# Layer-1 attention: PSUM banks regrouped, with three score banks and the max and output transposes moved into the projection banks

A Trainium2 kernel in raw Bass, reviewed for correctness before it was run.

## The reference

~~~python
import numpy as np
import jax
import jax.numpy as jnp
def _softmax(x, axis=-1):
    return jax.nn.softmax(x, axis=axis)
def _gelu(x):
    return jax.nn.gelu(x, approximate=True)
def _silu(x):
    return jax.nn.silu(x)
def _sigmoid(x):
    return jax.nn.sigmoid(x)
def _layernorm(x, axis=-1, eps=1e-05):
    m = jnp.mean(x, axis=axis, keepdims=True)
    v = jnp.var(x, axis=axis, keepdims=True)
    return (x - m) / jnp.sqrt(v + eps)
def _scatter_add(tgt, idx, src, axis=0):
    return tgt.at[idx].add(src)
def _segment_sum(src, seg, n):
    return jax.ops.segment_sum(src, seg, n)
kernel_name = 'mk_recurrent_d2_jaxref_r4_da5a5f'
def setup_inputs(seed: int=0):
    np.random.seed(seed)
    _w = jnp.asarray
    def _L0_attn_setup():
        import jax, jax.numpy as jnp
        import numpy as np
        HEADS = 16
        DIM_HEAD = 64
        B, T, C = (4, 512, 256)
        def apply_rope(x):
            d = x.shape[-1]
            seq_len = x.shape[1]
            inv_freq = 1.0 / 10000.0 ** (jnp.arange(0, d, 2, dtype=jnp.float32) / d)
            pos = jnp.arange(seq_len, dtype=jnp.float32)
            ang = pos[:, None] * inv_freq[None, :]
            sin = jnp.sin(ang)[None]
            cos = jnp.cos(ang)[None]
            x1, x2 = (x[..., 0::2], x[..., 1::2])
            rot = jnp.stack([x1 * cos - x2 * sin, x1 * sin + x2 * cos], axis=-1)
            return rot.reshape(x.shape)
        key = jax.random.key(seed)
        ks = jax.random.split(key, 6)
        inner = HEADS * DIM_HEAD
        w = 0.02
        return {'x': jax.random.normal(ks[0], (B, T, C), dtype=jnp.float32), 'Wq': jax.random.normal(ks[1], (C, inner), dtype=jnp.float32) * w, 'Wk': jax.random.normal(ks[2], (C, inner), dtype=jnp.float32) * w, 'Wv': jax.random.normal(ks[3], (C, inner), dtype=jnp.float32) * w, 'Wo': jax.random.normal(ks[4], (inner, C), dtype=jnp.float32) * w, 'bo': jnp.zeros((C,), dtype=jnp.float32)}
    _L0_attn_in = _L0_attn_setup()
    def _L0_ffn_setup():
        import jax, jax.numpy as jnp
        import numpy as np
        DIM = 256
        HIDDEN = 768
        SCALE = 1.0 / 127.0
        def _dequant(w_int, dtype):
            return w_int.astype(dtype) * jnp.asarray(SCALE, dtype)
        key = jax.random.key(seed)
        k_x, k_g, k_u, k_d = jax.random.split(key, 4)
        x = jax.random.normal(k_x, (4, 512, DIM), dtype=jnp.float32)
        w_gate = jax.random.randint(k_g, (HIDDEN, DIM), -127, 128, dtype=jnp.int32)
        w_up = jax.random.randint(k_u, (HIDDEN, DIM), -127, 128, dtype=jnp.int32)
        w_down = jax.random.randint(k_d, (DIM, HIDDEN), -127, 128, dtype=jnp.int32)
        return {'x': x, 'w_gate': w_gate, 'w_up': w_up, 'w_down': w_down}
    _L0_ffn_in = _L0_ffn_setup()
    def _L1_attn_setup():
        import jax, jax.numpy as jnp
        import numpy as np
        EMBED_DIM = 256
        NUM_HEADS = 16
        HEAD_DIM = EMBED_DIM // NUM_HEADS
        key = jax.random.key(seed)
        ks = jax.random.split(key, 9)
        s = 1.0 / np.sqrt(EMBED_DIM)
        mk = lambda k: jax.random.uniform(k, (EMBED_DIM, EMBED_DIM), jnp.float32, -s, s)
        bk = lambda k: jax.random.uniform(k, (EMBED_DIM,), jnp.float32, -s, s)
        return {'input_tensor': jax.random.normal(ks[0], (4, 512, EMBED_DIM), jnp.float32), 'wq': mk(ks[1]), 'bq': bk(ks[2]), 'wk': mk(ks[3]), 'bk_': bk(ks[4]), 'wv': mk(ks[5]), 'bv': bk(ks[6]), 'wo': mk(ks[7]), 'bo': bk(ks[8])}
    _L1_attn_in = _L1_attn_setup()
    def _L1_ffn_setup():
        import jax, jax.numpy as jnp
        import numpy as np
        D_MODEL = 256
        D_FF = 704
        N_EXPERTS = 8
        key = jax.random.key(seed)
        k_in, k1, k2, k3 = jax.random.split(key, 4)
        scale = 0.02
        inputs = jax.random.normal(k_in, (4, N_EXPERTS * 512, D_MODEL), dtype=jnp.float32)
        w1 = jax.random.normal(k1, (N_EXPERTS, D_MODEL, D_FF), dtype=jnp.float32) * scale
        w3 = jax.random.normal(k3, (N_EXPERTS, D_MODEL, D_FF), dtype=jnp.float32) * scale
        w2 = jax.random.normal(k2, (N_EXPERTS, D_FF, D_MODEL), dtype=jnp.float32) * scale
        return {'inputs': inputs, 'w1': w1, 'w3': w3, 'w2': w2}
    _L1_ffn_in = _L1_ffn_setup()
    _d = {'L0_attn_x': _L0_attn_in['x'], 'L0_attn_Wq': _L0_attn_in['Wq'], 'L0_attn_Wk': _L0_attn_in['Wk'], 'L0_attn_Wv': _L0_attn_in['Wv'], 'L0_attn_Wo': _L0_attn_in['Wo'], 'L0_attn_bo': _L0_attn_in['bo'], 'L0_ffn_w_gate': _L0_ffn_in['w_gate'], 'L0_ffn_w_up': _L0_ffn_in['w_up'], 'L0_ffn_w_down': _L0_ffn_in['w_down'], 'L1_attn_wq': _L1_attn_in['wq'], 'L1_attn_bq': _L1_attn_in['bq'], 'L1_attn_wk': _L1_attn_in['wk'], 'L1_attn_bk_': _L1_attn_in['bk_'], 'L1_attn_wv': _L1_attn_in['wv'], 'L1_attn_bv': _L1_attn_in['bv'], 'L1_attn_wo': _L1_attn_in['wo'], 'L1_attn_bo': _L1_attn_in['bo'], 'L1_ffn_w1': _L1_ffn_in['w1'], 'L1_ffn_w3': _L1_ffn_in['w3'], 'L1_ffn_w2': _L1_ffn_in['w2']}
    _x0 = _d['L0_attn_x']
    _d['L0_attn_x'] = jax.random.normal(jax.random.fold_in(jax.random.key(seed), 1), (8, 512, 256), dtype=_x0.dtype)
    del _x0
    return _d
def reference(L0_attn_x, L0_attn_Wq, L0_attn_Wk, L0_attn_Wv, L0_attn_Wo, L0_attn_bo, L0_ffn_w_gate, L0_ffn_w_up, L0_ffn_w_down, L1_attn_wq, L1_attn_bq, L1_attn_wk, L1_attn_bk_, L1_attn_wv, L1_attn_bv, L1_attn_wo, L1_attn_bo, L1_ffn_w1, L1_ffn_w3, L1_ffn_w2):
    def _L0_attn_ref(x, Wq, Wk, Wv, Wo, bo):
        import jax, jax.numpy as jnp
        import numpy as np
        HEADS = 16
        DIM_HEAD = 64
        B, T, C = (4, 512, 256)
        def apply_rope(x):
            d = x.shape[-1]
            seq_len = x.shape[1]
            inv_freq = 1.0 / 10000.0 ** (jnp.arange(0, d, 2, dtype=jnp.float32) / d)
            pos = jnp.arange(seq_len, dtype=jnp.float32)
            ang = pos[:, None] * inv_freq[None, :]
            sin = jnp.sin(ang)[None]
            cos = jnp.cos(ang)[None]
            x1, x2 = (x[..., 0::2], x[..., 1::2])
            rot = jnp.stack([x1 * cos - x2 * sin, x1 * sin + x2 * cos], axis=-1)
            return rot.reshape(x.shape)
        b, t, c = x.shape
        h, d = (HEADS, DIM_HEAD)
        scale = d ** (-0.5)
        def split_heads(z):
            return z.reshape(b, t, h, d).transpose(0, 2, 1, 3).reshape(b * h, t, d)
        q = split_heads(x @ Wq)
        k = split_heads(x @ Wk)
        v = split_heads(x @ Wv)
        q = apply_rope(q)
        k = apply_rope(k)
        sim = jnp.einsum('bid,bjd->bij', q, k) * scale
        causal = jnp.tril(jnp.ones((t, t), dtype=bool))
        sim = jnp.where(causal[None], sim, -jnp.inf)
        attn = jax.nn.softmax(sim, axis=-1)
        out = jnp.einsum('bij,bjd->bid', attn, v)
        out = out.reshape(b, h, t, d).transpose(0, 2, 1, 3).reshape(b, t, h * d)
        return out @ Wo + bo
    def _L0_ffn_ref(x, w_gate, w_up, w_down):
        import jax, jax.numpy as jnp
        import numpy as np
        DIM = 256
        HIDDEN = 768
        SCALE = 1.0 / 127.0
        def _dequant(w_int, dtype):
            return w_int.astype(dtype) * jnp.asarray(SCALE, dtype)
        wg = _dequant(w_gate, x.dtype)
        wu = _dequant(w_up, x.dtype)
        wd = _dequant(w_down, x.dtype)
        gate = jnp.einsum('bsd,hd->bsh', x, wg)
        up = jnp.einsum('bsd,hd->bsh', x, wu)
        h = jax.nn.silu(gate) * up
        return jnp.einsum('bsh,dh->bsd', h, wd)
    def _L1_attn_ref(input_tensor, wq, bq, wk, bk_, wv, bv, wo, bo):
        import jax, jax.numpy as jnp
        import numpy as np
        EMBED_DIM = 256
        NUM_HEADS = 16
        HEAD_DIM = EMBED_DIM // NUM_HEADS
        B, S, E = input_tensor.shape
        H, D = (NUM_HEADS, HEAD_DIM)
        q = input_tensor @ wq.T + bq
        k = input_tensor @ wk.T + bk_
        v = input_tensor @ wv.T + bv
        q = q.reshape(B, S, H, D).transpose(0, 2, 1, 3)
        k = k.reshape(B, S, H, D).transpose(0, 2, 1, 3)
        v = v.reshape(B, S, H, D).transpose(0, 2, 1, 3)
        scores = jnp.einsum('bhsd,bhtd->bhst', q, k) / jnp.sqrt(jnp.float32(D))
        attn = jax.nn.softmax(scores, axis=-1)
        out = jnp.einsum('bhst,bhtd->bhsd', attn, v)
        out = out.transpose(0, 2, 1, 3).reshape(B, S, E)
        return out @ wo.T + bo
    def _L1_ffn_ref(inputs, w1, w3, w2):
        import jax, jax.numpy as jnp
        import numpy as np
        D_MODEL = 256
        D_FF = 704
        N_EXPERTS = 8
        B, T, D = inputs.shape
        E = w1.shape[0]
        C = T // E
        x = inputs.reshape(B, E, C, D)
        gate = jnp.einsum('becd,edf->becf', x, w1)
        up = jnp.einsum('becd,edf->becf', x, w3)
        h = jax.nn.silu(gate) * up
        out = jnp.einsum('becf,efd->becd', h, w2)
        return out.reshape(B, T, D)
    x = L0_attn_x
    xn = _layernorm(x, axis=-1)
    s = _L0_attn_ref(xn, L0_attn_Wq, L0_attn_Wk, L0_attn_Wv, L0_attn_Wo, L0_attn_bo)
    g = _silu(_L0_ffn_ref(xn, L0_ffn_w_gate, L0_ffn_w_up, L0_ffn_w_down))
    x = x + s * g
    xn = _layernorm(x, axis=-1)
    s = _L1_attn_ref(xn, L1_attn_wq, L1_attn_bq, L1_attn_wk, L1_attn_bk_, L1_attn_wv, L1_attn_bv, L1_attn_wo, L1_attn_bo)
    g = _silu(_L1_ffn_ref(xn, L1_ffn_w1, L1_ffn_w3, L1_ffn_w2))
    x = x + s * g
    return x
_drawn_inputs = setup_inputs
def setup_inputs(seed=0):
    import zlib
    import numpy as np
    out = dict(_drawn_inputs(seed))
    spreads = {'L0_attn_bo': (0.0, 0.1)}
    factors = {'L1_attn_wq': 8.0,
     'L1_attn_bq': 8.0,
     'L1_attn_wk': 8.0,
     'L1_attn_wv': 8.0,
     'L1_attn_bv': 8.0,
     'L1_attn_wo': 8.0,
     'L1_attn_bo': 32.319,
     'L1_ffn_w1': 8.0,
     'L1_ffn_w3': 8.0,
     'L1_ffn_w2': 8.0,
     'L1_attn_bk_': 8.0}
    for name, (base, spread) in spreads.items():
        noise = np.random.default_rng([zlib.crc32(name.encode()), seed]).standard_normal(out[name].shape)
        drawn = base * np.exp(spread * noise) if base else spread * noise
        out[name] = jnp.asarray(drawn.astype(out[name].dtype))
    for name, factor in factors.items():
        out[name] = (out[name] * factor).astype(out[name].dtype)
    return out
~~~

## The kernel before

This version passed the check below.

Parts that the change does not touch are left out, as marked.

~~~python
from contextlib import ExitStack
import numpy as np
import concourse.bass as bass
from concourse import mybir
from concourse.alu_op_type import AluOpType as ALU
ACT = mybir.ActivationFunctionType
AXX = mybir.AxisListType.X
F32 = mybir.dt.float32
F32R = mybir.dt.float32r
BF16 = mybir.dt.bfloat16
I32 = mybir.dt.int32
P = 128
B, T, C = 8, 512, 256
NT = T // P
NC = C // P
EPS = 1e-5
H0, D0 = 16, 64
NP0 = H0 // 2
PC0 = 6 * D0
F0 = 768
NF0 = F0 // P
DEQ = 1.0 / 127.0
# ... lines 23 to 30 left out
CE = T // E1
SOFF = [0, 128, 384, 768]
PTOFF = [0, 512, 1024, 896]
NEG = -1.0e30
# ... lines 35 to 41 left out
class Mem:
    def __init__(self, nc, ctx):
        self.nc, self.ctx = nc, ctx
    def sb(self, name, shape, dt=F32):
        return self.ctx.enter_context(self.nc.sbuf_tensor(name, shape, dt))
    def ps(self, name, shape, dt=F32):
        return self.ctx.enter_context(self.nc.psum_tensor(name, shape, dt))
    def sem(self, name):
        return self.ctx.enter_context(self.nc.semaphore(name))
def setup_constants(nc, m, c):
# ... lines 52 to 55 left out
    with nc.Block() as block:
        @block.gpsimd
        def _(pool):
            pool.memset(c.ident[:], 0.0).then_inc(set_done, 1)
            pool.memset(c.identb[:], 0.0).then_inc(set_done, 1)
            pool.memset(c.maskb[:], 0.0).then_inc(set_done, 1)
# ... lines 62 to 68 left out
def load_layer0(nc, m, c, io):
# ... lines 70 to 80 left out
    with ExitStack() as ctx:
# ... lines 82 to 107 left out
        with nc.Block() as block:
# ... lines 109 to 123 left out
            def _(act):
                for i in range(NC):
# ... lines 126 to 128 left out
                    act.mul(o[:, :, 0:2 * D0], v[:, :, 0:2 * D0], 1.0 / 8.0).then_inc(hi_done, 1)
                    act.copy(o[:, :, 2 * D0:], v[:, :, 2 * D0:]).then_inc(hi_done, 1)
                act.wait_ge(wo_in, 16)
                act.copy(c.wo_hi[:], wo_raw[:]).then_inc(hi_done, 1)
                act.wait_ge(wg_in, 16)
                act.copy(flat(c.wg), wg_int[:]).then_inc(int_cast, 1)
                act.wait_ge(wu_in, 16)
                act.copy(flat(c.wu), wu_int[:]).then_inc(int_cast, 1)
                act.wait_ge(aggr_done, B * NT)
                act.wait_ge(eps_set, 1)
                act.activation(dev[:], aggr[:, :, 1], ACT.Sqrt, bias=eps[:]).then_inc(dev_done, 1)
                act.wait_ge(wd_in, 16)
                act.copy(flat(c.wd), wd_int[:]).then_inc(int_cast, 1)
                act.wait_ge(int_cast, 3)
            @block.vector
# ... lines 144 to 168 left out
def layer0(nc, m, c, io):
    with ExitStack() as ctx:
# ... lines 171 to 235 left out
        SLOT = (3, 0, 3, 0)
        FOUR = (3, 0, 1, 2)
        HALF = (slice(0, D0), slice(D0, 2 * D0))
# ... lines 239 to 242 left out
        with nc.Block() as block:
# ... lines 244 to 271 left out
            def _(pe):
# ... lines 273 to 277 left out
                def gate_up(b):
                    for f in range(NF0):
                        for j, wt in enumerate((c.wg, c.wu)):
                            bank = (3 + 2 * f + j) % 4
                            if f < 2:
                                pe.wait_ge(so_done, NT * b + 2 * f + j + 1)
                                if f == 0:
                                    pe.wait_ge(rope_mult, NT * NP0 * b + 3 + j)
# ... lines 286 to 319 left out
                def scores(n, h):
                    pe.wait_ge(k_stacked[h], 32 * n + 32)
                    for i in range(NT):
# ... lines 323 to 329 left out
                        for m in (i - 1, i) if i % 2 else ():
                            bank, at = score(m)
                            pe.matmul(sc[:, bank, at + m * P:at + (m + 1) * P], c.identb[:], c.maskb[:],
                                      start=False, stop=(m > 0)).then_inc(s_done, 1)
                def turn_p(n, h, j):
                    if j == 2 - 2 * h:
# ... lines 336 to 343 left out
                def weigh(n, hp):
# ... lines 345 to 352 left out
                    mm.then_inc(av_done, 1)
                def pair(b, hp, slot="project", turn=True, first=False):
                    n = b * NP0 + hp
                    if first:
# ... lines 357 to 472 left out
            def _(act):
                def exps(n, h, tiles=range(NT)):
                    for i in tiles:
                        act.wait_ge(max_done, 8 * n + 4 * h + (2, 2, 3, 4)[i])
                        bank, at = score(i)
                        act.activation(pr[:, h, SOFF[i]:SOFF[i] + (i + 1) * P], sc[:, bank, at:at + (i + 1) * P], ACT.Exp,
                                       bias=nmax[:, h, i:i + 1], accum_out=rsum[:, h, i:i + 1]).then_inc(exp_done, 1)
                def turn_x(b):
                    for k in range(NC):
                        act.wait_ge(xn_turned, NC * b + k + 1)
                        act.copy(xt_hi[:, k, :], w[:, SLOT[k], :]).then_inc(xt_hi_done, 1)
                def take_v(n, hp, i, bank):
                    act.wait_ge(proj_done, NT * n + i + 1)
                    act.copy(v_ring[:, hp % 4 * NT + i, :], w[:, bank, 4 * D0:PC0]).then_inc(v_done, 1)
                def take_qk(n, h, banks=w):
                    own, other = HALF[h], HALF[1 - h]
                    act.wait_ge(qk_turned, 2 * n + 2)
                    act.copy(qs[own, h, :], banks[own, 1, :]).then_inc(stack_hi, 1)
                    act.wait_ge(qk_turned, 2 * n + 3)
                    act.copy(k1[own, h, :], banks[own, 2, :]).then_inc(stack_hi, 1)
                def take_o(n, hp):
                    act.wait_ge(av_done, n + 2)
                    act.copy(ho_hi[:, bass.ds(hp, 1), :].rearrange("p o t -> p (o t)"), po[:, :]).then_inc(o_hi_done, 1)
                def take_p(n):
                    for turn, (bank, at, width) in enumerate(((3, 1024, 256), (1, 0, 512), (2, 512, 512))):
                        act.wait_ge(p_turned, 6 * n + turn + 1)
                        act.copy(pt[:, 0, at:at + width], w[:, bank, 0:width]).then_inc(pt_a_copied, 1)
                def pair(b, hp, slot="project", turn=True, first=False):
                    n = b * NP0 + hp
                    ahead = (n + 2, hp + 2) if slot == "project" else (n + 1, 0)
# ... lines 503 to 521 left out
                def row(b, last=False):
                    n = b * NP0
                    for f in range(NF0 + 1):
# ... lines 525 to 529 left out
                        if f > 0:
                            act.wait_ge(hid_done, NF0 * b + f)
                            act.copy(ho_hi[:, f - 1, :], hid[:, (f - 1) % 2, :]).then_inc(hid_hi_done, 1)
                    take_qk(n, 0, sc)
                    for i in range(2):
# ... lines 535 to 539 left out
                    for i in range(NT):
                        act.wait_ge(down_done, NT * b + i + 1)
                        act.copy(gate[:, i, :], w[:, FOUR[i], 0:C]).then_inc(g_done, 1)
                    pair(b, 0, first=True)
                    for hp in range(1, NP0 - 2):
# ... lines 545 to 549 left out
                    act.activation(gate[:], gate[:], ACT.Silu, scale=DEQ).then_inc(gate_done, 1)
                act.copy(nmax[:, 0, 0:1], c.ident[:, 0:1]).then_inc(exp_done, 4)
                turn_x(0)
                for i in range(NT):
# ... lines 554 to 557 left out
            def _(dve):
# ... lines 559 to 568 left out
                def maxima(n, h):
                    for i in range(NT):
                        bank, at = score(i)
                        dve.wait_ge(s_done, 8 * n + 4 * h + (2, 2, 3, 4)[i])
                        dve.tensor_reduce(nmax[:, h, i:i + 1], sc[:, bank, at:at + (i + 1) * P], AXX, ALU.max,
                                          negate=True).then_inc(max_done, 1)
                def take_p(n):
                    for j, (at, width) in enumerate(((0, 512), (512, 512), (1024, 256))):
# ... lines 577 to 597 left out
                def take_o(n, hp):
                    dve.wait_ge(o_hi_done, n + 1)
                    at = bass.ds(hp, 1)
                    dve.tensor_tensor(ho_lo[:, at, :].rearrange("p o t -> p (o t)"), po[:, :],
                                      ho_hi[:, at, :].bitcast(F32).rearrange("p o t -> p (o t)"), ALU.subtract).then_inc(o_lo_done, 1)
                def pair(b, hp, slot="project", turn=True, first=False):
                    n = b * NP0 + hp
                    ahead = n + 2 if slot == "project" else n + 1
# ... lines 606 to 628 left out
                def row(b, first=False, last=False):
# ... lines 630 to 659 left out
                    for i in range(NT):
                        dve.wait_ge(wo_done, NT * b + i + 1)
                        if i > 1:
                            dve.wait_ge(mul_done, NT * b + i - 1)
                            dve.wait_ge(x1_ready, NT * b + i - 1)
                        dve.tensor_tensor(so[:, i % 2, :], w[:, FOUR[i], 0:C], c.bo[:], ALU.add).then_inc(so_done, 1)
                norm(0)
                turn_x(0)
# ... lines 668 to 675 left out
            def _(pool):
# ... lines 677 to 699 left out
                def row(b, last=False):
# ... lines 701 to 708 left out
                    for i in range(NT):
                        pool.wait_ge(so_done, NT * b + i + 5)
                        pool.wait_ge(gate_done, b + 1)
                        pool.tensor_tensor(so[:, i % 2, :], so[:, i % 2, :], gate[:, i, :], ALU.mult).then_inc(mul_done, 1)
# ... lines 713 to 738 left out
def rest_z(dve, c, n, s, src):
    dve.wait_ge(c.zt_hi_done, 2 * n + s + 1)
    dve.scalar_tensor_tensor(out=c.zt[:, 1, s, :], in0=src, scalar=c.bz[:, 2 * s + n % 2:2 * s + n % 2 + 1],
                             in1=c.zt[:, 0, s, :].bitcast(F32), op0=ALU.add, op1=ALU.subtract).then_inc(c.zt_lo_done, 1)
def store_z(sp, c, io, n):
    for s, parts in enumerate(((0, 1, 0), (0, 0, 1))):
        sp.wait_ge(c.zt_hi_done, 2 * n + s + 1)
        sp.wait_ge(c.zt_lo_done, 2 * n + s + 1)
        for r, part in enumerate(parts):
            sp.dma_start(io.z1[n % 2, s, :, r], c.zt[:, part, s, :].bitcast(F32)).then_inc(c.z_stored, 16)
def experts(nc, c, io):
    with ExitStack() as ctx:
# ... lines 751 to 759 left out
        SPLIT = 3
# ... lines 761 to 811 left out
        with nc.Block() as block:
# ... lines 813 to 862 left out
            def _(pool):
                pool.memset(c.sel[2 * S3:P], 0.0).then_inc(sel_set, 1)
                pool.wait_ge(sel_set, 1)
                for row in (0, 2):
# ... lines 867 to 876 left out
            def _(act):
                def split(e, u, part):
                    if part == 0:
                        act.wait_ge(down_done, NT * (e - 1))
                    if part < 2:
                        act.wait_ge(w13_in, 48 * e + 48)
                        act.copy((w1h, w3h)[part][u][:], (r1, r3)[part][:]).then_inc(hi13, 1)
                    else:
                        act.wait_ge(w2_in, 48 * e + 48)
                        act.copy(w2h[u][:], r2[:]).then_inc(hi2, 1)
                def split_attention(part):
                    if part == 0:
# ... lines 889 to 891 left out
                    elif part == 1:
                        act.copy(c.w1h0[:, :, C:], r1[:, :, C:]).then_inc(a_hi_done, 1)
                    else:
                        act.copy(c.w2h0[:, 0:NC, :], r2[:, 0:NC, :]).then_inc(a_hi_done, 1)
                def ffn(e, u, last=False):
                    for f in range(NF1 + 1):
# ... lines 898 to 903 left out
                        if f > 0:
                            act.wait_ge(hid_done, NF1 * e + f)
                            part = rows_of(f - 1)
                            act.copy(hh[part, f - 1, :], hid[part, (f - 1) % 2, :]).then_inc(hid_hi_done, 1)
                        if f in (1, 3, 5):
                            if last:
# ... lines 910 to 923 left out
                def turned_hi(b):
                    for k in range(NC):
                        act.wait_ge(xn_turned, NC * b + k + 1)
                        act.copy(c.xt1_hi[:, k, b * T:(b + 1) * T], dn[:, b % 2 * NC + k, :]).then_inc(xt_hi_done, 1)
                act.wait_ge(aggr_done, B * NT)
                act.wait_ge(eps_set, 1)
                act.activation(dev[:], aggr[:, :, 1], ACT.Sqrt, bias=eps[:]).then_inc(dev_done, 1)
                act.wait_ge(rstd_done, 2)
                for b in range(B):
# ... lines 933 to 941 left out
                    if b == SPLIT:
                        act.wait_ge(w13_in, 48)
                        act.copy(w1h[0][:], r1[:]).then_inc(hi13, 1)
                        act.copy(w3h[0][:], r3[:]).then_inc(hi13, 1)
                turned_hi(B - 1)
                act.wait_ge(w2_in, 48)
                act.copy(w2h[0][:], r2[:]).then_inc(hi2, 1)
                for e in range(E1):
                    ffn(e, e % 2, last=e == E1 - 1)
# ... lines 951 to 1024 left out
            def _(pe):
                def tokens(xt, k, e):
                    return xt[:, k, :].rearrange("p (b e k) -> p b e k", b=B, e=E1)[:, :, bass.ds(e, 1), :].rearrange("p b o k -> p b (o k)")
                def ffn(e, u, last=False):
# ... lines 1029 to 1066 left out
                    for i in range(NT):
                        a = hh[:, f, i * P:(i + 1) * P]
                        pe.matmul(dn[:, i, 0:C], a, w2h[u][:, f, :], start=False, stop=False)
                        pe.matmul(dn[:, i, 0:C], a, w2l[u][:, f, :], start=False, stop=True).then_inc(down_done, 1)
                for b in range(B):
                    pe.wait_ge(xn_act, NT // 2 * (b + 1))
# ... lines 1073 to 1083 left out
def attention1(nc, c, io):
    HG = H1 // NG1
    with ExitStack() as ctx:
        t = Mem(nc, ctx)
        wq_hi, wq_lo, wo_hi, wo_lo = c.w1h0, c.w1l0, c.w2h0, c.w2l0
        bv, bo, sel = c.bv1, c.bo1, c.sel
        xs_hi, xs_lo = (t.sb(n, [P, 2, NC, T], F32R) for n in ("xs_hi", "xs_lo"))
        x1 = t.sb("x1_sb", [P, NT, C])
        g1 = t.sb("g1_sb", [P, NT, C])
        vn = t.sb("vn", [P, NT, C])
        qb = t.sb("qb", [P, NG1, 2, T], F32R)
        kb = t.sb("kb", [P, NG1, HG, T], F32R)
        vs = t.sb("vs", [P, NT, H1, 2 * D1])
        pt = t.sb("pt1", [P, 2, HG, NT, T])
        nm = t.sb("nm", [P, 2, NT, HG])
        sn = t.sb("sn", [P, NT, 4, 2 * D1], F32R)
        ou = t.sb("ou", [P, T])
        inv = t.sb("inv", [P, NT, HG, 1])
        on = t.sb("on", [P, NT, C])
        ot_hi, ot_lo = (t.sb(n, [P, NC, T], F32R) for n in ("ot_hi", "ot_lo"))
        so = t.sb("so1", [P, 2, C])
        ps = t.ps("ps", [P, 2, 512])
        pst = t.ps("pst", [P, 2, 512])
        po = t.ps("po1", [P, 512])
        pn = t.ps("pn", [P, 512])
        w = t.ps("w1a", [P, 2, 512])
        sn_hi_done = t.sem("a_sn_hi_done")
        xs_in = [t.sem(f"a_xs_in{r}") for r in range(2)]
        xg_in = t.sem("a_xg_in")
        x_stored = t.sem("a_x_stored")
        x_done = t.sem("a_x_done")
        zs_set = t.sem("a_zs_set")
        sel_copied = t.sem("a_sel_copied")
        vs_set = t.sem("a_vs_set")
        kz_dve = t.sem("a_kz_dve")
        kz_pool = t.sem("a_kz_pool")
        vp_done = t.sem("a_vp_done")
        vn_done = t.sem("a_vn_done")
        stack_in = [t.sem(f"a_stack_in{g}") for g in range(NG1)]
        s_done = t.sem("a_s_done")
        max_done = t.sem("a_max_done")
        sn_done = t.sem("a_sn_done")
        n_turned = t.sem("a_n_turned")
        n_dve = t.sem("a_n_dve")
        n_act = t.sem("a_n_act")
        st_done = t.sem("a_st_done")
        exp_done = t.sem("a_exp_done")
        vs_done = t.sem("a_vs_done")
        av_done = t.sem("a_av_done")
        ou_done = t.sem("a_ou_done")
        o_turned = t.sem("a_o_turned")
        inv_done = t.sem("a_inv_done")
        on_done = t.sem("a_on_done")
        on_turned = t.sem("a_on_turned")
        ot_hi_done = t.sem("a_ot_hi_done")
        ot_lo_done = t.sem("a_ot_lo_done")
        out_done = t.sem("a_out_done")
        so_done = t.sem("a_so_done")
        mul_done = t.sem("a_mul_done")
        Z_PE, Z_ACT, Z_DVE = ((0, 2), (2, 0)), ((0, 3), (2, 1)), ((1, 1), (2, 2))
        V_PE, V_DVE = ((1, 0), (1, 3), (2, 1), (2, 3)), ((1, 1), (2, 0), (2, 2), (3, 0))
        O_PE, O_DVE = ((0, 2), (1, 1), (2, 0), (2, 3)), ((0, 3), (1, 2), (2, 1), (3, 0))
        with nc.Block() as block:
            @block.sync
            def _(sp):
                def load_xs(b):
                    sp.dma_start(xs_hi[:, b % 2].bitcast(F32), io.xt1_hi[:, :, bass.ds(b * T, T)]).then_inc(xs_in[b % 2], 16)
                    sp.dma_start(xs_lo[:, b % 2].bitcast(F32), io.xt1_lo[:, :, bass.ds(b * T, T)]).then_inc(xs_in[b % 2], 16)
                def load_xg(b):
                    for dst, src in ((x1, io.x1), (g1, io.gate1)):
                        sp.dma_start(dst[:], src[bass.ds(b, 1)].rearrange("o (t p) c -> p (o t) c", p=P)).then_inc(xg_in, 16)
                def store(b):
                    sp.wait_ge(x_done, NT * b + NT + 2)
                    sp.dma_start(io.out[bass.ds(b, 1)].rearrange("o (t p) c -> p (o t) c", p=P), x1[:]).then_inc(x_stored, 16)
                    sp.wait_ge(x_stored, 16 * b + 16)
                def load_stacks(q):
                    n, g = q // 2, q % NG1
                    sp.wait_ge(c.z_stored, 96 * n + 96)
                    if q < NG1:
                        sp.wait_ge(kz_pool, g + 1)
                    else:
                        sp.wait_ge(st_done, 16 * (q - NG1) + 16)
                    heads = slice(g % 2 * HG * D1, (g % 2 + 1) * HG * D1)
                    zq, zk = (io.z1[n % 2, s, heads].rearrange("(a e d) r t -> e (d r) a t", e=2, d=D1) for s in range(2))
                    for e in range(2):
                        rows = slice(e * S3, (e + 1) * S3)
                        sp.dma_start(qb[rows, g].bitcast(F32), zq[e]).then_inc(stack_in[g], 16)
                        sp.dma_start(kb[rows, g].rearrange("p (a e) t -> p e a t", e=2)[:, e].bitcast(F32), zk[e]).then_inc(stack_in[g], 16)
                def store_half(b, u):
                    if b > 0:
# ... lines 1174 to 1201 left out
            def _(pool):
                pool.sem_inc(x_done, 2)
                pool.memset(kb[0:2 * S3, 0, HG // 2:HG].bitcast(F32), 0.0).then_inc(kz_pool, 1)
                for g in range(1, NG1):
                    pool.memset(kb[0:2 * S3, g].bitcast(F32), 0.0).then_inc(kz_pool, 1)
                pool.memset(sn[:].bitcast(F32), 0.0).then_inc(zs_set, 1)
                pool.memset(vs[:], 0.0).then_inc(vs_set, 1)
                pool.wait_ge(vs_set, 1)
                pool.memset(vs[:, :, :, D1:D1 + 1], 1.0).then_inc(vs_set, 1)
                def finish(b):
                    for i in range(NT):
                        pool.wait_ge(so_done, NT * b + i + 1)
                        if i == 0:
                            pool.wait_ge(xg_in, 32 * b + 32)
# ... lines 1216 to 1221 left out
            def _(pe):
                def project_half(b, u, s):
                    bank = w[:, s, :]
                    if s == 0:
                        pe.wait_ge(xs_in[b % 2], 32 * (b // 2) + 32)
                    if b == 0:
                        pe.wait_ge(vn_done, NT // 2 + s + 1)
                    elif u == 1 and b == 1:
                        pe.wait_ge(vn_done, NT * b + NT // 2 + s + 1)
                    elif u == 1:
                        pe.wait_ge(ot_lo_done, NC * (b - 2) + s + 1)
                    elif b < 3:
                        pe.wait_ge(c.zt_lo_done, 2 * (2 * b - 1) + s + 1)
                    else:
                        pe.wait_ge(so_done, NT * (b - 3) + NT // 2 + s + 1)
                    project_z(pe, c, 2 * b + u, s, bank, (xs_hi[:, b % 2], xs_lo[:, b % 2]))
                def project_v(b, i):
                    if i > 1:
                        pe.wait_ge(vn_done, NT * b + i - 1)
                    elif b > 0:
                        pe.wait_ge(c.zt_lo_done, 4 * b + i + 1)
                    else:
                        pe.wait_ge(xs_in[0], 32)
                    for k in range(NC):
                        xh, xl = (a[:, b % 2, k, i * P:(i + 1) * P] for a in (xs_hi, xs_lo))
                        pe.matmul(w[:, i % 2, 0:C], xh, wq_hi[:, k, 2 * C:], start=(k == 0), stop=False)
                        pe.matmul(w[:, i % 2, 0:C], xh, wq_lo[:, k, 2 * C:], start=False, stop=False)
                        mm = pe.matmul(w[:, i % 2, 0:C], xl, wq_hi[:, k, 2 * C:], start=False, stop=(k == NC - 1))
                    mm.then_inc(vp_done, 1)
                def score(q, g, h, i):
                    if h == 0 and i == 0:
                        pe.wait_ge(stack_in[g], 64 * (q // NG1) + 64)
                    n = 16 * q + 4 * h + i
                    pe.wait_ge(max_done, n)
                    pe.matmul(ps[:, i % 2, :], qb[0:2 * S3, g, h // 2, i * P:(i + 1) * P], kb[0:2 * S3, g, h, :],
                              start=True, stop=True).then_inc(s_done, 1)
                def score_t(q, g, h, i):
                    if h == 0 and i == 0:
                        pe.wait_ge(n_dve, q + 1)
                        pe.wait_ge(n_act, q + 1)
                    n = 16 * q + 4 * h + i
                    pe.wait_ge(exp_done, n)
                    pe.matmul(pst[:, i % 2, :], kb[:, g, h, i * P:(i + 1) * P], qb[:, g, h // 2, :],
                              start=True, stop=True).then_inc(st_done, 1)
                def weigh(q, g, kt, rows_done):
                    if kt == 0:
                        pe.wait_ge(exp_done, 16 * q + 17)
                        pe.wait_ge(ou_done, q)
                        pe.wait_ge(vs_done, rows_done)
                    for h in range(HG):
                        mm = pe.matmul(po[2 * D1 * h:2 * D1 * (h + 1), :], vs[:, kt, g * HG + h, :], pt[:, g % 2, h, kt, :],
                                       start=(kt == 0), stop=(kt == NT - 1))
                    if kt == NT - 1:
                        mm.then_inc(av_done, 1)
                def turn_n(q):
                    pe.wait_ge(sn_done, q + 1)
                    if not isinstance(q, int) or q > 3:
                        pe.wait_ge(on_done, q - 2)
                    for i in range(NT):
                        mm = pe.transpose(pn[:, i * P:(i + 1) * P], sn[:, i].rearrange("p a b -> p (a b)").bitcast(F32), c.ident[:])
                    mm.then_inc(n_turned, 1)
                def turn_o(q, n_turns):
                    pe.wait_ge(ou_done, q + 1)
                    pe.wait_ge(n_dve, n_turns)
                    pe.wait_ge(n_act, n_turns)
                    for i in range(NT):
                        mm = pe.transpose(pn[:, i * P:(i + 1) * P], ou[:, i * P:(i + 1) * P], c.ident[:])
                    mm.then_inc(o_turned, 1)
                def turn_on(b, k):
                    if k == 0:
                        pe.wait_ge(on_done, NG1 * b + NG1)
                    if b < B - 2:
                        pe.wait_ge(vn_done, NT * (b + 2) + NT // 2 + k + 1)
                    else:
                        pe.wait_ge(so_done, NT * (b - 1) + NT // 2 + k + 1)
                    for i in range(NT):
                        mm = pe.transpose(w[:, k, i * P:(i + 1) * P], on[:, i, k * P:(k + 1) * P], c.ident[:])
                    mm.then_inc(on_turned, 1)
                def out_project(b, i):
                    if i < 2:
                        pe.wait_ge(ot_lo_done, NC * b + NC)
                        if b < B - 2:
                            pe.wait_ge(c.zt_lo_done, 4 * (b + 2) + 2 + i + 1)
                    else:
                        pe.wait_ge(so_done, NT * b + i - 1)
                    for k in range(NC):
                        oh, ol = (a[:, k, i * P:(i + 1) * P] for a in (ot_hi, ot_lo))
                        pe.matmul(w[:, i % 2, 0:C], oh, wo_hi[:, k, :], start=(k == 0), stop=False)
                        pe.matmul(w[:, i % 2, 0:C], oh, wo_lo[:, k, :], start=False, stop=False)
                        mm = pe.matmul(w[:, i % 2, 0:C], ol, wo_hi[:, k, :], start=False, stop=(k == NC - 1))
                    mm.then_inc(out_done, 1)
                def group(b, g, first=False, last=False):
                    q = NG1 * b + g
                    more1, more2 = (not (last and g + n >= NG1) for n in (1, 2))
                    back1, back2 = (not (first and g < n) for n in (1, 2))
                    for h in range(HG):
                        for i in range(NT):
                            if h < HG - 1 and more1:
                                score(q + 1, (g + 1) % NG1, h + 1, i)
                            elif h == HG - 1 and more2:
                                score(q + 2, (g + 2) % NG1, 0, i)
                            score_t(q, g, h, i)
                            if g % 2 == 0 and (h, i) in Z_PE and not last:
                                project_half(b + 1, g // 2, Z_PE.index((h, i)))
                            if g == 1 and (h, i) in V_PE and not last:
                                project_v(b + 1, V_PE.index((h, i)))
                            if g == 3 and (h, i) in O_PE and not first:
                                out_project(b - 1, O_PE.index((h, i)))
                            if h == 1 and i == 2 and back2:
# ... lines 1331 to 1346 left out
                for b in range(B):
                    for g in range(NG1):
                        group(b, g, first=b == 0, last=b == B - 1)
                q = NG1 * B - 1
                for kt in range(NT):
                    weigh(q, NG1 - 1, kt, B)
                for g in (q - 1, q):
                    pe.wait_ge(on_done, g)
                    turn_o(g, q + 1)
                for k in range(NC):
                    turn_on(B - 1, k)
                for i in range(NT):
                    out_project(B - 1, i)
            @block.vector
            def _(dve):
                def maximum(q, g, h, i):
                    if h == 0 and i == 0 and not (isinstance(q, int) and q < 2):
                        dve.wait_ge(sn_done, q - 1)
                    dve.wait_ge(s_done, 16 * q + 4 * h + i + 1)
                    dve.tensor_reduce(nm[:, g % 2, i, h:h + 1], ps[:, i % 2, :], AXX, ALU.max, negate=True).then_inc(max_done, 1)
                def split_n(q, g):
                    dve.wait_ge(max_done, 16 * q + 17)
                    dve.wait_ge(n_turned, q)
                    v = nm[:, g % 2].rearrange("p t (a b) -> p t a b", a=2)
                    dve.tensor_copy(sn[:, :, 0:2, 0:2], v).then_inc(sn_hi_done, 1)
                    dve.wait_ge(sn_hi_done, q + 1)
                    dve.tensor_tensor(sn[:, :, 0:2, 2:4], v, sn[:, :, 0:2, 0:2].bitcast(F32), ALU.subtract).then_inc(sn_done, 1)
                def take_n(q, g):
                    dve.wait_ge(n_turned, q + 1)
                    dve.tensor_copy(qb[2 * S3:P, g, 0, :], pn[0:2 * D1, :]).then_inc(n_dve, 1)
                def take_o(q, g):
                    dve.wait_ge(o_turned, q + 1)
                    v = pn[:].rearrange("p (t h d) -> p t h d", t=NT, h=HG)
                    dve.reciprocal(inv[:], v[:, :, :, D1:D1 + 1]).then_inc(inv_done, 1)
                    dve.wait_ge(inv_done, q + 1)
                    dve.tensor_tensor(on[:, :, g * HG * D1:(g + 1) * HG * D1].rearrange("p t (h d) -> p t h d", h=HG),
                                      v[:, :, :, 0:D1], inv[:].to_broadcast([P, NT, HG, D1]), ALU.mult).then_inc(on_done, 1)
                def take_v(b, i):
                    dve.wait_ge(vp_done, NT * b + i + 1)
                    if b > 0:
                        dve.wait_ge(vs_done, b)
                    dve.tensor_tensor(vn[:, i, :], w[:, i % 2, 0:C], bv[:], ALU.add).then_inc(vn_done, 1)
                def split_ot(b, k):
                    dve.wait_ge(ot_hi_done, NC * b + k + 1)
                    dve.tensor_tensor(ot_lo[:, k, :], w[:, k, :], ot_hi[:, k, :].bitcast(F32), ALU.subtract).then_inc(ot_lo_done, 1)
                def take_out(b, i):
                    dve.wait_ge(out_done, NT * b + i + 1)
                    dve.wait_ge(x_done, NT * b + i + 1)
                    dve.tensor_tensor(so[:, i % 2, :], w[:, i % 2, 0:C], bo[:], ALU.add).then_inc(so_done, 1)
                def group(b, g, first=False, last=False):
                    q = NG1 * b + g
                    more1, more2 = (not (last and g + n >= NG1) for n in (1, 2))
                    back2 = not (first and g < 2)
                    for h in range(HG):
                        if h == HG - 1 and more1:
                            split_n(q + 1, g + 1)
                        for i in range(NT):
# ... lines 1404 to 1418 left out
                            if h == HG - 1 and i == 1 and more1:
                                take_n(q + 1, (g + 1) % NG1)
                dve.memset(kb[0:2 * S3, 0, 0:HG // 2].bitcast(F32), 0.0).then_inc(kz_dve, 1)
                dve.memset(inv[:], 0.0).then_inc(max_done, 1)
                dve.wait_ge(zs_set, 1)
                for h in range(HG):
# ... lines 1425 to 1432 left out
                    maximum(1, 1, 0, i)
                take_n(0, 0)
                for b in range(B):
                    for g in range(NG1):
                        group(b, g, first=b == 0, last=b == B - 1)
                for q in (NG1 * B - 2, NG1 * B - 1):
                    take_o(q, q % NG1)
                for k in range(NC):
                    split_ot(B - 1, k)
                for i in range(NT):
                    take_out(B - 1, i)
            @block.scalar
            def _(act):
                def exps(q, g, h, i):
                    act.wait_ge(st_done, 16 * q + 4 * h + i + 1)
                    act.activation(pt[:, g % 2, h, i, :], pst[:, i % 2, :], ACT.Exp).then_inc(exp_done, 1)
                def take_n(q, g):
                    act.wait_ge(n_turned, q + 1)
                    act.copy(qb[2 * S3:P, g, 1, :], pn[2 * D1:4 * D1, :]).then_inc(n_act, 1)
                def take_o(q):
                    act.wait_ge(av_done, q + 1)
                    act.wait_ge(o_turned, q)
                    act.copy(ou[:], po[:]).then_inc(ou_done, 1)
                def pass_v(b):
                    act.wait_ge(vn_done, NT * b + NT)
                    act.wait_ge(av_done, NG1 * b)
                    act.copy(vs[:, :, :, 0:D1], vn[:].rearrange("p t (h d) -> p t h d", d=D1)).then_inc(vs_done, 1)
                def turn_on(b, k):
                    act.wait_ge(on_turned, NC * b + k + 1)
                    act.copy(ot_hi[:, k, :], w[:, k, :]).then_inc(ot_hi_done, 1)
                def group(b, g, first=False, last=False):
                    q = NG1 * b + g
                    more1 = not (last and g + 1 >= NG1)
                    back2 = not (first and g < 2)
                    for h in range(HG):
                        if h == 0 and g == 1 and not first:
                            pass_v(b)
                        for i in range(NT):
                            exps(q, g, h, i)
                            if h == 0 and i == 0 and back2:
                                take_o(q - 2)
                            if g % 2 == 0 and (h, i) in Z_ACT and not last:
                                s = Z_ACT.index((h, i))
                                round_z(act, c, 2 * (b + 1) + g // 2, s, w[:, s, :])
# ... lines 1477 to 1480 left out
                def pick(g):
                    act.copy(kb[2 * S3:P, g].rearrange("p (a e) t -> p a e t", e=2),
                             sel[2 * S3:P].unsqueeze(1).to_broadcast([P - 2 * S3, 2, 2, T])).then_inc(sel_copied, 1)
                pick(0)
                pick(1)
# ... lines 1486 to 1490 left out
                pick(3)
                act.copy(ou[:, 0:1], c.ident[:, 0:1]).then_inc(exp_done, 1)
                take_n(0, 0)
                for b in range(B):
# ... lines 1495 to 1526 left out
def kernel(**inputs):
# ... lines 1528 to 1554 left out
    aps = {k: nc.dram_tensor(k, v.shape, mybir.dt.from_np(v.dtype), kind="ExternalInput").ap() for k, v in arrays.items()}
    (io.x, io.wqkv0, io.wo0, io.bo0, io.wg0, io.wu0, io.wd0, io.rope, io.wqkv1, io.bz1, io.bv1, io.wo1, io.bo1,
     io.w1, io.w3, io.w2) = aps.values()
    io.x1 = nc.dram_tensor("x1_scratch", (B, T, C), F32, kind="Internal").ap()
    io.gate1 = nc.dram_tensor("gate1_scratch", (B, T, C), F32, kind="Internal").ap()
    io.xt1_hi = nc.dram_tensor("xt1_hi_scratch", (P, NC, B * T), F32, kind="Internal").ap()
    io.xt1_lo = nc.dram_tensor("xt1_lo_scratch", (P, NC, B * T), F32, kind="Internal").ap()
    io.z1 = nc.dram_tensor("z1_scratch", (2, 2, P, 3, T), F32, kind="Internal").ap()
    io.out = nc.dram_tensor("out_dram", (B, T, C), F32, kind="ExternalOutput").ap()
# ... lines 1564 to 1567 left out
~~~

## The change

The change gives the score matmuls of the second attention a third PSUM bank, so that TensorE can run one more score ahead of the VectorE maxima. To stay within eight banks it drops `pn`; the transposes of the negated maxima (`turn_n`) and of the weighted sums (`turn_o`) now land in the two projection banks `w`. `NBANK` chooses the bank for each head group, and extra semaphore waits in `turn_n`, `turn_o`, `turn_on`, `project_v` and `out_project` hold each write until the bank's last reader has finished.

~~~diff
--- before.py
+++ after.py
@@ -1101,12 +1101,11 @@
         inv = t.sb("inv", [P, NT, HG, 1])
         on = t.sb("on", [P, NT, C])
         ot_hi, ot_lo = (t.sb(n, [P, NC, T], F32R) for n in ("ot_hi", "ot_lo"))
         so = t.sb("so1", [P, 2, C])
-        ps = t.ps("ps", [P, 2, 512])
+        ps = t.ps("ps", [P, 3, 512])
         pst = t.ps("pst", [P, 2, 512])
         po = t.ps("po1", [P, 512])
-        pn = t.ps("pn", [P, 512])
         w = t.ps("w1a", [P, 2, 512])
         sn_hi_done = t.sem("a_sn_hi_done")
         xs_in = [t.sem(f"a_xs_in{r}") for r in range(2)]
         xg_in = t.sem("a_xg_in")
@@ -1139,8 +1138,9 @@
         ot_lo_done = t.sem("a_ot_lo_done")
         out_done = t.sem("a_out_done")
         so_done = t.sem("a_so_done")
         mul_done = t.sem("a_mul_done")
+        NBANK = (0, 0, 1, 0)
         Z_PE, Z_ACT, Z_DVE = ((0, 2), (2, 0)), ((0, 3), (2, 1)), ((1, 1), (2, 2))
         V_PE, V_DVE = ((1, 0), (1, 3), (2, 1), (2, 3)), ((1, 1), (2, 0), (2, 2), (3, 0))
         O_PE, O_DVE = ((0, 2), (1, 1), (2, 0), (2, 3)), ((0, 3), (1, 2), (2, 1), (3, 0))
         with nc.Block() as block:
@@ -1237,8 +1237,10 @@
                     project_z(pe, c, 2 * b + u, s, bank, (xs_hi[:, b % 2], xs_lo[:, b % 2]))
                 def project_v(b, i):
                     if i > 1:
                         pe.wait_ge(vn_done, NT * b + i - 1)
+                        if i == 2 and b > 1:
+                            pe.wait_ge(on_done, NG1 * (b - 1))
                     elif b > 0:
                         pe.wait_ge(c.zt_lo_done, 4 * b + i + 1)
                     else:
                         pe.wait_ge(xs_in[0], 32)
@@ -1251,10 +1253,11 @@
                 def score(q, g, h, i):
                     if h == 0 and i == 0:
                         pe.wait_ge(stack_in[g], 64 * (q // NG1) + 64)
                     n = 16 * q + 4 * h + i
-                    pe.wait_ge(max_done, n)
-                    pe.matmul(ps[:, i % 2, :], qb[0:2 * S3, g, h // 2, i * P:(i + 1) * P], kb[0:2 * S3, g, h, :],
+                    if n > 2:
+                        pe.wait_ge(max_done, n - 1)
+                    pe.matmul(ps[:, n % 3, :], qb[0:2 * S3, g, h // 2, i * P:(i + 1) * P], kb[0:2 * S3, g, h, :],
                               start=True, stop=True).then_inc(s_done, 1)
                 def score_t(q, g, h, i):
                     if h == 0 and i == 0:
                         pe.wait_ge(n_dve, q + 1)
@@ -1273,28 +1276,49 @@
                                        start=(kt == 0), stop=(kt == NT - 1))
                     if kt == NT - 1:
                         mm.then_inc(av_done, 1)
                 def turn_n(q):
+                    b, g = q // NG1, q % NG1
                     pe.wait_ge(sn_done, q + 1)
-                    if not isinstance(q, int) or q > 3:
+                    if q > 3:
                         pe.wait_ge(on_done, q - 2)
-                    for i in range(NT):
-                        mm = pe.transpose(pn[:, i * P:(i + 1) * P], sn[:, i].rearrange("p a b -> p (a b)").bitcast(F32), c.ident[:])
+                    if g == 2 and b < B - 1:
+                        pe.wait_ge(vn_done, NT * (b + 1) + NT)
+                    elif g == 2:
+                        pe.wait_ge(so_done, NT * (b - 2) + NT)
+                    elif g == 0 and b > 1:
+                        pe.wait_ge(so_done, NT * (b - 2) + 3)
+                    elif b < B - 1:
+                        pe.wait_ge(c.zt_lo_done, 2 * (2 * (b + 1) + g // 2) + 1 if q > 0 else 3)
+                    for i in range(NT):
+                        mm = pe.transpose(w[:, NBANK[g], i * P:(i + 1) * P], sn[:, i].rearrange("p a b -> p (a b)").bitcast(F32), c.ident[:])
                     mm.then_inc(n_turned, 1)
                 def turn_o(q, n_turns):
+                    b, g = (q + 2) // NG1, (q + 2) % NG1
                     pe.wait_ge(ou_done, q + 1)
                     pe.wait_ge(n_dve, n_turns)
                     pe.wait_ge(n_act, n_turns)
-                    for i in range(NT):
-                        mm = pe.transpose(pn[:, i * P:(i + 1) * P], ou[:, i * P:(i + 1) * P], c.ident[:])
+                    if b < B - 1 and g % 2 == 0:
+                        pe.wait_ge(c.zt_lo_done, 2 * (2 * (b + 1) + g // 2) + 1)
+                    elif b < B - 1 and g == 1:
+                        pe.wait_ge(vn_done, NT * (b + 1) + 1)
+                    elif b == B:
+                        pe.wait_ge(so_done, NT * (B - 2) + 3)
+                    elif g == 3 and b > 0:
+                        pe.wait_ge(so_done, NT * (b - 1) + 1)
+                    for i in range(NT):
+                        mm = pe.transpose(w[:, 0, i * P:(i + 1) * P], ou[:, i * P:(i + 1) * P], c.ident[:])
                     mm.then_inc(o_turned, 1)
                 def turn_on(b, k):
                     if k == 0:
                         pe.wait_ge(on_done, NG1 * b + NG1)
                     if b < B - 2:
                         pe.wait_ge(vn_done, NT * (b + 2) + NT // 2 + k + 1)
                     else:
                         pe.wait_ge(so_done, NT * (b - 1) + NT // 2 + k + 1)
+                    if k == 1 and b < B - 1:
+                        pe.wait_ge(n_dve, NG1 * b + NG1 + 3)
+                        pe.wait_ge(n_act, NG1 * b + NG1 + 3)
                     for i in range(NT):
                         mm = pe.transpose(w[:, k, i * P:(i + 1) * P], on[:, i, k * P:(k + 1) * P], c.ident[:])
                     mm.then_inc(on_turned, 1)
                 def out_project(b, i):
@@ -1303,8 +1327,10 @@
                         if b < B - 2:
                             pe.wait_ge(c.zt_lo_done, 4 * (b + 2) + 2 + i + 1)
                     else:
                         pe.wait_ge(so_done, NT * b + i - 1)
+                        if i == 2 and b < B - 1:
+                            pe.wait_ge(on_done, NG1 * (b + 1) + 2)
                     for k in range(NC):
                         oh, ol = (a[:, k, i * P:(i + 1) * P] for a in (ot_hi, ot_lo))
                         pe.matmul(w[:, i % 2, 0:C], oh, wo_hi[:, k, :], start=(k == 0), stop=False)
                         pe.matmul(w[:, i % 2, 0:C], oh, wo_lo[:, k, :], start=False, stop=False)
@@ -1361,10 +1387,11 @@
             def _(dve):
                 def maximum(q, g, h, i):
                     if h == 0 and i == 0 and not (isinstance(q, int) and q < 2):
                         dve.wait_ge(sn_done, q - 1)
-                    dve.wait_ge(s_done, 16 * q + 4 * h + i + 1)
-                    dve.tensor_reduce(nm[:, g % 2, i, h:h + 1], ps[:, i % 2, :], AXX, ALU.max, negate=True).then_inc(max_done, 1)
+                    n = 16 * q + 4 * h + i
+                    dve.wait_ge(s_done, n + 1)
+                    dve.tensor_reduce(nm[:, g % 2, i, h:h + 1], ps[:, n % 3, :], AXX, ALU.max, negate=True).then_inc(max_done, 1)
                 def split_n(q, g):
                     dve.wait_ge(max_done, 16 * q + 17)
                     dve.wait_ge(n_turned, q)
                     v = nm[:, g % 2].rearrange("p t (a b) -> p t a b", a=2)
@@ -1372,12 +1399,12 @@
                     dve.wait_ge(sn_hi_done, q + 1)
                     dve.tensor_tensor(sn[:, :, 0:2, 2:4], v, sn[:, :, 0:2, 0:2].bitcast(F32), ALU.subtract).then_inc(sn_done, 1)
                 def take_n(q, g):
                     dve.wait_ge(n_turned, q + 1)
-                    dve.tensor_copy(qb[2 * S3:P, g, 0, :], pn[0:2 * D1, :]).then_inc(n_dve, 1)
+                    dve.tensor_copy(qb[2 * S3:P, g, 0, :], w[0:2 * D1, NBANK[g], :]).then_inc(n_dve, 1)
                 def take_o(q, g):
                     dve.wait_ge(o_turned, q + 1)
-                    v = pn[:].rearrange("p (t h d) -> p t h d", t=NT, h=HG)
+                    v = w[:, 0, :].rearrange("p (t h d) -> p t h d", t=NT, h=HG)
                     dve.reciprocal(inv[:], v[:, :, :, D1:D1 + 1]).then_inc(inv_done, 1)
                     dve.wait_ge(inv_done, q + 1)
                     dve.tensor_tensor(on[:, :, g * HG * D1:(g + 1) * HG * D1].rearrange("p t (h d) -> p t h d", h=HG),
                                       v[:, :, :, 0:D1], inv[:].to_broadcast([P, NT, HG, D1]), ALU.mult).then_inc(on_done, 1)
@@ -1447,9 +1474,9 @@
                     act.wait_ge(st_done, 16 * q + 4 * h + i + 1)
                     act.activation(pt[:, g % 2, h, i, :], pst[:, i % 2, :], ACT.Exp).then_inc(exp_done, 1)
                 def take_n(q, g):
                     act.wait_ge(n_turned, q + 1)
-                    act.copy(qb[2 * S3:P, g, 1, :], pn[2 * D1:4 * D1, :]).then_inc(n_act, 1)
+                    act.copy(qb[2 * S3:P, g, 1, :], w[2 * D1:4 * D1, NBANK[g], :]).then_inc(n_act, 1)
                 def take_o(q):
                     act.wait_ge(av_done, q + 1)
                     act.wait_ge(o_turned, q)
                     act.copy(ou[:], po[:]).then_inc(ou_done, 1)
~~~

## The check

The check is the build for the chip, then a run in the instruction-level simulator with its race detector on. The run must end, and the outputs must be finite and agree with the reference within bounds. The ways it can end:

A. it passes
B. a data race: two accesses to the same memory (SBUF, PSUM or DRAM) that nothing orders, a PSUM bank conflict among them
C. a semaphore race: a wait that different increments can meet, or an increment or clear that is not ordered with a wait and can change what the wait sees
D. deadlock or hang: instructions wait on each other for ever, whether the build finds the cycle, the simulator stops, or the run times out
E. NaN or inf turns up in an output or on the way
F. wrong values: finite, but they differ from the reference by more than the check allows
G. a read of memory that was never written or still holds another tile's data, or an access out of bounds
H. the build refuses the kernel: no space, an operand or instruction that the hardware rules do not allow, or a check of the builder such as low-precision accumulation
I. the chip stops the program with an error

## The review, before the run

**Space.** `ps` 3, `pst` 2, `po` 1 and `w` 2 make eight 2 KiB banks, the whole of PSUM. Each transpose set fills one bank. Safe.

**Score ring.** `max_done` starts at 1 from `dve.memset(inv[:], 0.0)`. Score n uses bank `n % 3` and needs maximum n-3, so `max_done >= n - 1`. That is what `if n > 2: pe.wait_ge(max_done, n - 1)` asks, and `maximum` uses the same `n % 3`. Safe.

**Readers of the transposed maxima.** VectorE reads `w[0:2 * D1, ...]` and ScalarE `w[2 * D1:4 * D1, ...]`. These are different 32-partition quadrants, as they were in `pn`. `score_t(q, …, 0, 0)` waits `n_dve` and `n_act >= q + 1`, so every bank write later in group q follows `take_n(q)`.

**`turn_o` in group q.**
- g even: it waits for `rest_z` of s=0, value 2(2(b+1)+g//2)+1. That projection was issued at (0,2) of the same group, so the value is reachable.
- g=1: it waits for `take_v(b+1, 0)`, projected at (1,0).
- g=3: it waits for `take_out(b-1, 0)`, projected at (0,2).

All are earlier in PE order.

**`project_v` i=2** waits `on_done >= NG1 * (b - 1)`, which is `take_o(q-2)` of the calling group. `out_project` i=2 waits 4(b+1)+2, which is also right.

**`turn_on` k=1** waits for `take_n(4b+6)`, the bank-1 user (g=2). This requires `turn_n` of that group to come first on PE; the placement is in unshown lines but fits the choice of bank 1.

**`turn_n(3)`** has no `on_done` wait, but `sn_done >= 4` follows `take_o(0)` on VectorE, provided `take_o` precedes `split_n` there. The old `pn` code relied on the same thing.

**`turn_n` waits, by (b, g) of its own q; it is called in group q-1.**
- g=1, called in (b,0): zt_lo 2·2(b+1)+1, projected in (b,0). Reachable.
- g=3, called in (b,2): zt_lo 2(2(b+1)+1)+1, projected in (b,2). Reachable.
- g=2: `vn_done` or `so_done`, both earlier. Reachable.
- g=0, b>1, called in (b-1,3): `so_done >= NT*(b-2)+3`, from `out_project(b-2, 2)` in that group. Reachable.
- q=0: the special value 3, from `project_half(0,1,0)`. Reachable.
- q=4, b=1, g=0: `elif g == 0 and b > 1` is false, so it falls into `elif b < B - 1`. There it waits `zt_lo_done >= 2*(2*2+0)+1 = 9`.

The q=4 case is the place that deserves the least trust. `rest_z` for (n, s) brings `zt_lo_done` to 2n+s+1. Batch 0's own two halves supply 4, group (0,0) two more and group (0,2) two more, so 8 is the maximum by the end of batch 0.

The ninth increment is `rest_z` for n=4, s=0. It needs `round_z`, which needs `project_half(2, 0, 0)`. PE issues that at (0,2) of group (1,0).

Before it, PE must pass `score_t(4, 0, 0, 0)`, which waits `n_dve >= 5`. That is `take_n(4)`, which needs `n_turned >= 5` and therefore `turn_n(4)` itself. So `turn_n(4)` stands ahead of `project_half(2, 0, 0)` in PE order yet waits for its result.

PE stops there. ScalarE and VectorE then starve on `n_turned`, and no other engine increments `zt_lo_done`. The old `turn_n(4)` waited only on `sn_done` and `on_done`, so this cycle is new.

No race shows in groups 0 to 3 before that point. `turn_n(1)` waits 5, `turn_n(2)` waits `vn_done` 8, and `turn_n(3)` and `turn_o(0)` wait 7. All are correct and reachable.

Numerics, shapes and dtypes are unchanged; the same transposes only go to other banks.

A 2%, B 4%, C 1%, D 90%, E 0.5%, F 1%, G 0.5%, H 0.5%, I 0.5%.

Forecast: D

## The result

The version deadlocked.

~~~text
DeadlockException: Deadlock detected!
simulate(): machine quiescent with 55 timeline(s) still parked — deadlock:
  core 0 I-20939: parked on SemWait { wait: SyncWait { sync_type: semaphore, id: 224, ant_name: Some("a_st_done"), wait_mode: sem_ge_imm, wait_value: Some(64), wait_reg: None }, receive_overhead_ns: 0 }
  core 0 I-21291: parked on SemWait { wait: SyncWait { sync_type: semaphore, id: 236, ant_name: Some("a_so_done"), wait_mode: sem_ge_imm, wait_value: Some(1), wait_reg: None }, receive_overhead_ns: 8 }
  core 0 I-21924: parked on DeviceAcquire { device: Engine { engine: PE, component: WAIT_STAGE }, role: OTHER, parts: DeviceParts { mask: 65535, mode: 0 } }
  core 0 I-21924: parked on SemWait { wait: SyncWait { sync_type: semaphore, id: 161, ant_name: Some("zt_lo_done"), wait_mode: sem_ge_imm, wait_value: Some(9), wait_reg: None }, receive_overhead_ns: 29 }
  core 0 I-21925: parked on DeviceAcquire { device: Engine { engine: PE, component: WAIT_STAGE }, role: OTHER, parts: DeviceParts { mask: 65535, mode: 0 } }
  core 0 I-21926: parked on DeviceAcquire { device: Engine { engine: PE, component: WAIT_STAGE }, role: OTHER, parts: DeviceParts { mask: 65535, mode: 0 } }
  core 0 I-21927: parked on DeviceAcquire { device: Engine { engine: PE, component: WAIT_STAGE }, role: OTHER, parts: DeviceParts { mask: 65535, mode: 0 } }
  core 0 I-21929: parked on DeviceAcquire { device: Engine { engine: PE, component: WAIT_STAGE }, role: OTHER, parts: DeviceParts { mask: 65535, mode: 0 } }
  core 0 I-21931: parked on DeviceAcquire { device: Engine { engine: PE, component: WAIT_STAGE }, role: OTHER, parts: DeviceParts { mask: 65535, mode: 0 } }
  core 0 I-21933: parked on DeviceAcquire { device: Engine { engine: PE, component: WAIT_STAGE }, role: OTHER, parts: DeviceParts { mask: 65535, mode: 0 } }
  core 0 I-21935: parked on DeviceAcquire { device: Engine { engine: PE, component: WAIT_STAGE }, role: OTHER, parts: DeviceParts { mask: 65535, mode: 0 } }
  core 0 I-25697: parked on SemWait { wait: SyncWait { sync_type: semaphore, id:
~~~

## The repair

A later version passed the same check. Against the failing version:

~~~diff
--- before.py
+++ after.py
@@ -1279,22 +1279,24 @@
                 def turn_n(q):
                     b, g = q // NG1, q % NG1
                     pe.wait_ge(sn_done, q + 1)
                     if q > 3:
                         pe.wait_ge(on_done, q - 2)
                     if g == 2 and b < B - 1:
                         pe.wait_ge(vn_done, NT * (b + 1) + NT)
                     elif g == 2:
                         pe.wait_ge(so_done, NT * (b - 2) + NT)
+                    elif q == 0:
+                        pe.wait_ge(c.zt_lo_done, 3)
                     elif g == 0 and b > 1:
                         pe.wait_ge(so_done, NT * (b - 2) + 3)
-                    elif b < B - 1:
-                        pe.wait_ge(c.zt_lo_done, 2 * (2 * (b + 1) + g // 2) + 1 if q > 0 else 3)
+                    elif g % 2 and b < B - 1:
+                        pe.wait_ge(c.zt_lo_done, 2 * (2 * (b + 1) + g // 2) + 1)
                     for i in range(NT):
                         mm = pe.transpose(w[:, NBANK[g], i * P:(i + 1) * P], sn[:, i].rearrange("p a b -> p (a b)").bitcast(F32), c.ident[:])
                     mm.then_inc(n_turned, 1)
                 def turn_o(q, n_turns):
                     b, g = (q + 2) // NG1, (q + 2) % NG1
                     pe.wait_ge(ou_done, q + 1)
                     pe.wait_ge(n_dve, n_turns)
                     pe.wait_ge(n_act, n_turns)
                     if b < B - 1 and g % 2 == 0:
~~~

## Why

**The fault.** One branch of `turn_n(q)` covers a head group it does not fit:

`elif b < B - 1:`
`pe.wait_ge(c.zt_lo_done, 2 * (2 * (b + 1) + g // 2) + 1 if q > 0 else 3)`

For q=4, `b, g = q // NG1, q % NG1` gives b=1, g=0. The branch above it, `elif g == 0 and b > 1:`, is false. The wait becomes 2·(2·2+0)+1 = 9, the value in the tool text.

**Code order on PE.** The waiter, `turn_n(4)`, is issued in group 3 (b=0, g=3). VectorE takes its result there: `take_n(q + 1, …)` stands at `h == HG - 1 and i == 1`. Next comes group 4, whose first `score_t` waits `n_dve >= q + 1`, that is 5. After it, at (0,2), stands `project_half(2, 0, 0)`, from `Z_PE = ((0, 2), (2, 0))`.

**Who waits for whom.** `rest_z` for (n, s) brings `zt_lo_done` to 2n+s+1. Batch 0's own two halves give 4, and batch 0's projections for batch 1 give 8. The ninth increment belongs to n=4, s=0. It needs `round_z`, which needs `project_half(2, 0, 0)`. That matmul stands behind `turn_n(4)` in PE's own stream, so PE waits for work it has yet to issue.

**How the message fits.** Other waits on PE also come to 9: `turn_n(5)`, `turn_o(2)` and `project_v(2, 0)`. All stand behind the first `score_t` of group 4, which needs `n_turned >= 5`, and only `turn_n(4)` supplies that.

The tool text narrows it further. A wait for `a_st_done` at 64 is still parked, and the 64th increment is the last `score_t` of group 3 (16·3+16). PE therefore stopped inside group 3, where `turn_n(4)` is the only wait for 9. The `WAIT_STAGE` lines on PE show instructions queued there. The wait for `a_so_done` at 1 fits Pool's `finish(0)` at i=0, since VectorE never reaches `take_out(0, 0)`.

**The repair.** The working line is `elif g % 2 and b < B - 1:`. It keeps the `zt_lo_done` wait for g=1 and g=3, which are called in the same batch after the projection they name. With q=4 no branch applies, and only `sn_done` and `on_done >= q - 2` remain.

That is enough for bank 0. Its previous writer is `turn_o(1)` in group 3, and its reader `take_o(1)` brings `on_done` to 2, which is what q=4 waits for. Before that came `turn_n(3)`, whose readers are covered by `n_dve` and `n_act >= 4` at the first `score_t` of group 3. The last projection in bank 0, n=3 s=0, ends at `zt_lo_done` 7, and `turn_n(3)` already waits for 7.

The removed wait guarded no access, so this cures the fault rather than silencing the check. The later version passed with the race detector on.

The new branch `elif q == 0:` with `pe.wait_ge(c.zt_lo_done, 3)` only moves the old `else 3` case. It keeps q=0's wait now that the last branch excludes even g. Nothing in the three-bank score ring, the bank choice or the other new waits was altered.

**Not settled.** The call sites of `turn_n` and `turn_o` on PE are left out, so the exact tile of group 3 at which PE stopped is not shown. The tool list is cut off, so where VectorE and ScalarE parked is not visible. Either `load_stacks(7)` on sync or the last `exps` of group 3 on ScalarE can wait for `a_st_done` 64. The number I-20939 is lower than those of the Pool and PE waits, whose blocks are written after sync's and before ScalarE's; that points to sync without proving it.

## On a chip

The same program would hang on a chip, because the wait for 9 stands in PE's own stream ahead of the matmul that leads to the ninth increment. This rests on the code and on the Trainium skill: "TensorE: Matmul & The Clock Gate" says matmuls stay in program order, with only weight loads pulled ahead, and "Debugging Trainium Hangs" lists unsatisfiable semaphore waits as a usual cause of kernel hangs. It was not run on a chip.

## The review in hindsight

The review was right in letter, line and value. The deciding step was to evaluate `turn_n` for each (b, g) against the group that calls it, and to see that q=4 slips past `elif g == 0 and b > 1` into a wait for 9. It then counted the increments (4, then 6, then 8) and found the ninth behind `score_t(4, 0, 0, 0)`.

One sentence goes further than the printed code: "ScalarE and VectorE then starve on `n_turned`". VectorE does meet `take_n(4)` in group 3, at `h == HG - 1 and i == 1`, but the lines left out before it may hold a maximum that stops it first on `s_done`. PE stopped before the last `score_t` of group 3, however, so ScalarE may equally be parked in `exps` on `a_st_done`. The cut-off list does not decide it, and the forecast does not depend on it.

The review also stated that `turn_n(q)` "is called in group q-1" while those lines are left out. The still-parked wait for `a_st_done` 64 bears this out for q=4.

## What to carry to other kernels

When work moves into a shared PSUM bank and gains a guard wait computed from a loop index, evaluate the wait for every index at the place where the call is issued, not at the place where its result is used. A call made one group ahead can cross the batch boundary, so a formula that is right inside a batch can name a projection not yet issued. For each value, count the increments that can exist by then and check that neither the last one nor any instruction it depends on stands later in the waiter's own engine stream. The first trips, which a special case such as `b > 1` leaves out, need their own line in that table.
